# A change to a kernel

A Trainium2 kernel in Tile. Each change is traced through the code before it is run; then its result is given, and at the end why.

## The reference

~~~python
import numpy as np
import jax
import jax.numpy as jnp
def _softmax(x, axis=-1):
    return jax.nn.softmax(x, axis=axis)
def _gelu(x):
    return jax.nn.gelu(x, approximate=True)
def _silu(x):
    return jax.nn.silu(x)
def _sigmoid(x):
    return jax.nn.sigmoid(x)
def _layernorm(x, axis=-1, eps=1e-05):
    m = jnp.mean(x, axis=axis, keepdims=True)
    v = jnp.var(x, axis=axis, keepdims=True)
    return (x - m) / jnp.sqrt(v + eps)
def _scatter_add(tgt, idx, src, axis=0):
    return tgt.at[idx].add(src)
def _segment_sum(src, seg, n):
    return jax.ops.segment_sum(src, seg, n)
kernel_name = 'mk_xattn_seq_d1_seqx_r4_bc1146'
def setup_inputs(seed: int=0):
    np.random.seed(seed)
    _w = jnp.asarray
    def _rec_inputs():
        import jax
        import jax.numpy as jnp
        _rk = jax.random.key(seed)
        x = -0.0003929 + 0.9999 * jax.random.normal(jax.random.fold_in(_rk, 1), (32, 112, 512), jnp.float32)
        _lenS = 112 - jax.random.randint(jax.random.fold_in(_rk, 7), (32,), 0, max(1, 112 // 4) + 1, jnp.int32)
        _lenS2 = 375 - jax.random.randint(jax.random.fold_in(_rk, 8), (32,), 0, max(1, 375 // 4) + 1, jnp.int32)
        _ctx_2048P = jax.random.normal(jax.random.fold_in(_rk, 11), (32, 16, 512), jnp.float32)
        _ctx_2048c = jax.random.dirichlet(jax.random.fold_in(_rk, 511), 0.3 * jnp.ones((16,), jnp.float32), (32, 375))
        _ctx_2048t = jnp.einsum('bsk,bkd->bsd', _ctx_2048c, _ctx_2048P)
        _ctx_2048t = _ctx_2048t * jax.lax.rsqrt(jnp.mean(jnp.square(_ctx_2048t)) + 1e-12) * 0.953939
        ctx_2048 = -8.57375e-05 + 0.999917 * (_ctx_2048t + 0.3 * jax.random.normal(jax.random.fold_in(_rk, 611), (32, 375, 512), jnp.float32))
        _validS = jnp.arange(112)[None, :] < _lenS[:, None]
        _validS2 = jnp.arange(375)[None, :] < _lenS2[:, None]
        _causal = jnp.tril(jnp.ones((112, 112), dtype=bool))
        mask_BxS2_bf1 = jnp.ones((32, 375), dtype=bool)
        return (x, ctx_2048, mask_BxS2_bf1)
    x, ctx_2048, mask_BxS2_bf1 = _rec_inputs()
    def _L0_xattn_setup():
        import jax, jax.numpy as jnp
        import numpy as np
        HIDDEN = 512
        HEADS = 16
        HEAD_DIM = HIDDEN // HEADS
        LN_EPS = 1e-05
        GATE_INIT = 0.5
        def _layer_norm(x, gamma, beta):
            mu = jnp.mean(x, axis=-1, keepdims=True)
            var = jnp.mean(jnp.square(x - mu), axis=-1, keepdims=True)
            return (x - mu) * jax.lax.rsqrt(var + LN_EPS) * gamma + beta
        key = jax.random.key(seed)
        ks = jax.random.split(key, 8)
        B, T_TEXT, T_AUDIO = (4, 512, 375)
        s = 0.02
        return {'hidden_states': jax.random.normal(ks[0], (B, T_TEXT, HIDDEN), jnp.float32), 'audio_kv': jax.random.normal(ks[1], (B, T_AUDIO, HIDDEN), jnp.float32), 'audio_attention_mask': jnp.ones((B, T_AUDIO), dtype=bool), 'Wq': jax.random.normal(ks[2], (HIDDEN, HIDDEN), jnp.float32) * s, 'Wk': jax.random.normal(ks[3], (HIDDEN, HIDDEN), jnp.float32) * s, 'Wv': jax.random.normal(ks[4], (HIDDEN, HIDDEN), jnp.float32) * s, 'Wo': jax.random.normal(ks[5], (HIDDEN, HIDDEN), jnp.float32) * s, 'ln_gamma': jnp.ones((HIDDEN,), jnp.float32), 'ln_beta': jnp.zeros((HIDDEN,), jnp.float32), 'gate': jnp.array([GATE_INIT], jnp.float32)}
    _L0_xattn_all = _L0_xattn_setup()
    _L0_xattn_in = {k: v for k, v in _L0_xattn_all.items() if k in ('Wq', 'Wk', 'Wv', 'Wo', 'ln_gamma', 'ln_beta', 'gate')}
    del _L0_xattn_all
    return {'x': x, 'ctx_2048': ctx_2048, 'mask_BxS2_bf1': mask_BxS2_bf1, 'L0_xattn_Wq': _L0_xattn_in['Wq'], 'L0_xattn_Wk': _L0_xattn_in['Wk'], 'L0_xattn_Wv': _L0_xattn_in['Wv'], 'L0_xattn_Wo': _L0_xattn_in['Wo'], 'L0_xattn_ln_gamma': _L0_xattn_in['ln_gamma'], 'L0_xattn_ln_beta': _L0_xattn_in['ln_beta'], 'L0_xattn_gate': _L0_xattn_in['gate']}
def reference(x, ctx_2048, mask_BxS2_bf1, L0_xattn_Wq, L0_xattn_Wk, L0_xattn_Wv, L0_xattn_Wo, L0_xattn_ln_gamma, L0_xattn_ln_beta, L0_xattn_gate):
    import jax
    import jax.numpy as jnp
    def _L0_xattn_ref(hidden_states, audio_kv, audio_attention_mask, Wq, Wk, Wv, Wo, ln_gamma, ln_beta, gate):
        import jax, jax.numpy as jnp
        import numpy as np
        HIDDEN = 512
        HEADS = 16
        HEAD_DIM = HIDDEN // HEADS
        LN_EPS = 1e-05
        GATE_INIT = 0.5
        def _layer_norm(x, gamma, beta):
            mu = jnp.mean(x, axis=-1, keepdims=True)
            var = jnp.mean(jnp.square(x - mu), axis=-1, keepdims=True)
            return (x - mu) * jax.lax.rsqrt(var + LN_EPS) * gamma + beta
        B, Tt, D = hidden_states.shape
        Ta = audio_kv.shape[1]
        scale = HEAD_DIM ** (-0.5)
        a = _layer_norm(audio_kv, ln_gamma, ln_beta)
        Q = (hidden_states @ Wq.T).reshape(B, Tt, HEADS, HEAD_DIM).transpose(0, 2, 1, 3)
        K = (a @ Wk.T).reshape(B, Ta, HEADS, HEAD_DIM).transpose(0, 2, 1, 3)
        V = (a @ Wv.T).reshape(B, Ta, HEADS, HEAD_DIM).transpose(0, 2, 1, 3)
        scores = jnp.einsum('bhtd,bhsd->bhts', Q, K) * scale
        mask = audio_attention_mask[:, None, None, :]
        scores = jnp.where(mask, scores, jnp.float32(-jnp.inf))
        attn = jax.nn.softmax(scores, axis=-1)
        out = jnp.einsum('bhts,bhsd->bhtd', attn, V)
        out = out.transpose(0, 2, 1, 3).reshape(B, Tt, D)
        out = out @ Wo.T
        return hidden_states + jnp.tanh(gate) * out
    x = _L0_xattn_ref(x, ctx_2048, mask_BxS2_bf1, L0_xattn_Wq, L0_xattn_Wk, L0_xattn_Wv, L0_xattn_Wo, L0_xattn_ln_gamma, L0_xattn_ln_beta, L0_xattn_gate)
    return x
_drawn_inputs = setup_inputs
def setup_inputs(seed=0):
    import zlib
    import numpy as np
    out = dict(_drawn_inputs(seed))
    spreads = {'L0_xattn_ln_gamma': (1.0, 0.6), 'L0_xattn_ln_beta': (0.0, 0.8)}
    factors = {'L0_xattn_Wq': 8.0, 'L0_xattn_Wk': 8.0}
    for name, (base, spread) in spreads.items():
        noise = np.random.default_rng([zlib.crc32(name.encode()), seed]).standard_normal(out[name].shape)
        drawn = base * np.exp(spread * noise) if base else spread * noise
        out[name] = jnp.asarray(drawn.astype(out[name].dtype))
    for name, factor in factors.items():
        out[name] = (out[name] * factor).astype(out[name].dtype)
    return out
~~~

## The kernel

This version passes the check below.

~~~python
import heapq
import math
from contextlib import ExitStack
import concourse.bass as bass
import concourse.tile as tile
from concourse import mybir
from concourse.masks import make_identity
from concourse._compat import with_exitstack
F32 = mybir.dt.float32
F32R = mybir.dt.float32r
F16 = mybir.dt.float16
U32 = mybir.dt.uint32
AF = mybir.ActivationFunctionType
ALU = mybir.AluOpType
AX = mybir.AxisListType
PSUM = bass.MemoryType.PSUM
G = 4
H = 16
HD = 32
KT = 4
NC3 = 3
CP = 125
NAT = 6
CW = 126
NS = NC3 * CW
KP = NS + 2
VP = 2 * HD + 2
BIG = 32768.0
EXP_MASK = 0x7F800000
LOG_TOP = 12.0 * math.log(2.0)
EPS = 1e-5
SQRT_D = math.sqrt(512.0)
@with_exitstack
def xattn_kernel(
    ctx: ExitStack,
    tc: tile.TileContext,
    x: bass.AP,
    cx: bass.AP,
    mask: bass.AP,
    wq: bass.AP,
    wk: bass.AP,
    wv: bass.AP,
    wo: bass.AP,
    gamma: bass.AP,
    beta: bass.AP,
    gate: bass.AP,
    out: bass.AP,
):
    nc = tc.nc
    B, NQ, D = x.shape
    NG = B // G
    GQ = G * NQ
    AW = GQ + 16
    keep = ctx.enter_context(tc.tile_pool(name="keep", bufs=1))
    ps_pj = ctx.enter_context(tc.tile_pool(name="ps_pj", bufs=3, space=PSUM))
    ps_qk = ctx.enter_context(tc.tile_pool(name="ps_qk", bufs=2, space=PSUM))
    ps_mx = ctx.enter_context(tc.tile_pool(name="ps_mx", bufs=2, space=PSUM))
    ps_av = ctx.enter_context(tc.tile_pool(name="ps_av", bufs=1, space=PSUM))
    def kt(shape, dt, name):
        return keep.tile(shape, dt, name=name, tag=name)
    seq = [0]
    queue = []
    clock = [0.0]
    def put(pos, fn, *a):
        seq[0] += 1
        heapq.heappush(queue, (pos, seq[0], fn, a))
    def later(delay, fn, *a):
        put(clock[0] + delay, fn, *a)
    def drain():
        while queue:
            pos, _, fn, a = heapq.heappop(queue)
            clock[0] = pos
            fn(*a)
    def nm(s):
        seq[0] += 1
        return f"{s}_{seq[0]}"
    def bank():
        return ps_pj.tile([128, 512], F32, name=nm("pj"), tag="pj")
    ident = kt([128, 128], F32, "ident")
    wT = {}
    for w in "kvqo":
        wT[w] = (kt([128, KT, D], F32R, f"w{w}h"), kt([128, KT, D], F32R, f"w{w}l"))
    bk = kt([128, KT], F32, "bk")
    bv = kt([128, KT], F32, "bv")
    qmx = kt([128, 1], F32, "qmx")
    tg = kt([128, 1], F32, "tg")
    mbias = kt([128, NC3, B], F32, "mbias")
    mrow = kt([B, KP], F16, "mrow")
    kst_all = kt([128, 2, H, KP], F16, "kst")
    qst_all = kt([128, 3, H, NQ], F16, "qst")
    vct_all = kt([128, 2, NC3, H, VP], F16, "vct")
    at_all = kt([128, 2, NAT, AW], F16, "at")
    kst = [kst_all[:, i] for i in range(2)]
    qst = [qst_all[:, i] for i in range(3)]
    vct = [vct_all[:, i] for i in range(2)]
    ath = [at_all[:, 0, i] for i in range(NAT)]
    atl = [at_all[:, 1, i] for i in range(NAT)]
    aTh = kt([128, KT, NC3, CW], F32R, "aTh")
    aTl = kt([128, KT, NC3, CW], F32R, "aTl")
    khi = kt([128, KT, KP], F16, "khi")
    klo = kt([128, KT, KP], F16, "klo")
    x_pool = ctx.enter_context(tc.tile_pool(name="x_pool", bufs=1))
    cx_pool = ctx.enter_context(tc.tile_pool(name="cx_pool", bufs=2))
    def load_ctx(b):
        t = cx_pool.tile([128, NC3, D], F32, name=nm("cx"), tag="cx")
        src = cx[b].rearrange("(p c) f -> p c f", c=NC3)
        nc.sync.dma_start(out=t[0:112], in_=src[0:112])
        nc.sync.dma_start(out=t[112:CP], in_=src[112:CP])
        return t
    st = {}
    def load_next(b):
        st["cx", b] = load_ctx(b)
    w_pool = ctx.enter_context(tc.tile_pool(name="w_pool", bufs=2))
    xt_pool = ctx.enter_context(tc.tile_pool(name="xt_pool", bufs=1))
    q_pool = ctx.enter_context(tc.tile_pool(name="q_pool", bufs=2))
    mhalf = kt([128, NC3], F32, "mhalf")
    half = kt([128, KT], F32, "half")
    def ln(b, gap=1.2, lag=2.0):
        t = st["cx", b]
        s6 = w_pool.tile([128, NC3, 6], F32, name=nm("s6"), tag="s6")
        mv = w_pool.tile([128, NC3, 2], F32, name=nm("mv"), tag="mv")
        rs = w_pool.tile([128, NC3], F32, name=nm("rs"), tag="rs")
        ve = w_pool.tile([128, NC3], F32, name=nm("ve"), tag="ve")
        def stats(c):
            ins = nc.vector.bn_stats(out=s6[:CP, c], in_=t[:CP, c])
            if b in (1, 2):
                tc.keep_in_program_order(ins)
            nc.vector.bn_aggr(out=mv[:CP, c], in_=s6[:CP, c])
        def rstd():
            nc.gpsimd.tensor_scalar(out=ve[:CP], in0=mv[:CP, :, 1], scalar1=EPS, scalar2=None, op0=ALU.add)
            nc.gpsimd.tensor_tensor(rs[:CP], ve[:CP], mhalf[:CP], op=ALU.pow)
        def norm(c):
            nc.vector.tensor_scalar(
                out=t[:CP, c],
                in0=t[:CP, c],
                scalar1=mv[:CP, c, 0:1],
                scalar2=rs[:CP, c : c + 1],
                op0=ALU.subtract,
                op1=ALU.mult,
            )
        for c in range(NC3):
            later(gap * c, stats, c)
            later(gap * (c + 3) + lag, norm, c)
        later(gap * 2 + 0.1, rstd)
    def t_chunk(b, c):
        t = st["cx", b]
        p = bank()
        for k in range(KT):
            nc.tensor.transpose(p[:, 128 * k : 128 * k + CP], t[:CP, c, 128 * k : 128 * k + 128], ident[:CP, :CP])
        pv = p.rearrange("p (k s) -> p k s", k=KT)[:, :, 0:CP]
        hi, lo = aTh[:, :, c, 0:CP], aTl[:, :, c, 0:CP]
        later(0.5, lambda: nc.scalar.copy(hi, pv))
        later(1.3, lambda: nc.vector.tensor_tensor(lo, pv, hi, op=ALU.subtract))
    def split3(p, lhs, rhs, data_left=True):
        pairs = ((0, 0), (0, 1), (1, 0)) if data_left else ((0, 0), (1, 0), (0, 1))
        fns = []
        for i, (a, b) in enumerate(pairs):
            for k in range(KT):
                first, last = i == 0 and k == 0, i == 2 and k == KT - 1
                fns.append((lhs(a, k), rhs(b, k), first, last))
        for l, r, f, s in fns:
            nc.tensor.matmul(p, l, r, start=f, stop=s)
    def k_proj(b, m):
        p = bank()
        a = (aTh, aTl)
        split3(
            p[:, :NS],
            lambda i, k: wT["k"][i][:, k, 128 * m : 128 * m + 128],
            lambda i, k: a[i][:, k].rearrange("p c s -> p (c s)"),
            data_left=False,
        )
        pv, hi, lo, bi = p[:, :NS], khi[:, m, 0:NS], klo[:, m, 0:NS], bk[:, m : m + 1]
        later(2.0, lambda: nc.scalar.activation(hi, pv, AF.Identity, bias=bi))
        later(
            2.8,
            lambda: nc.vector.scalar_tensor_tensor(
                out=lo, in0=pv, scalar=bi, in1=hi, op0=ALU.add, op1=ALU.subtract
            ),
        )
    def q_load(g):
        t = x_pool.tile([128, G, D], F32, name=nm("x"), tag="x")
        nc.sync.dma_start(out=t[:NQ], in_=x[G * g : G * g + G].rearrange("b q f -> q b f"))
        st["x", g] = t
    def over(t, off, n=KT):
        d = "a b c d"[: 2 * len(t.shape) - 3]
        f = t.rearrange(f"p {d} -> p ({d})")
        return f[:, off : off + 2 * n * D].bitcast(F32).rearrange("p (m i) -> p m i", m=n)
    nat = {
        "k": over(qst_all, 0),
        "q": over(kst_all, H * KP),
        "v": over(vct_all, 2 * NC3 * H * VP - 2 * KT * D),
        "o": over(at_all, 0),
    }
    def load_perm(t, w):
        for j in range(4):
            nc.sync.dma_start(
                out=t[32 * j : 32 * j + 32],
                in_=w[128 * j : 128 * j + 128].rearrange("(m d) i -> d m i", d=HD),
            )
    def load_nat(t, w):
        nc.sync.dma_start(out=t, in_=w.rearrange("(m p) i -> p m i", p=128))
    def spread_max(dst, col):
        p = bank()
        n = col.shape[0]
        nc.tensor.matmul(p[:, :n], col.broadcast_to([n, 128]), ident[:n, :n], start=True, stop=True)
        later(0.5, lambda: nc.vector.tensor_reduce(out=dst, in_=p[:, :n], axis=AX.X, op=ALU.max))
    def pow2(dst, src):
        nc.vector.tensor_scalar(
            out=dst.bitcast(U32), in0=src.bitcast(U32), scalar1=EXP_MASK, scalar2=None, op0=ALU.bitwise_and
        )
    def k_stack(b, j):
        t = kst[b % 2]
        if j == 0:
            nc.sync.dma_start(out=t[96:97], in_=mrow[b : b + 1].unsqueeze(1).broadcast_to([1, H, KP]))
        for r, s in ((0, khi), (64, khi), (32, klo)):
            nc.sync.dma_start(out=t[r : r + 32, 4 * j : 4 * j + 4], in_=s[32 * j : 32 * j + 32])
    def v_proj(b, c):
        p = bank()
        a = (aTh, aTl)
        split3(
            p[:CP],
            lambda i, k: a[i][:, k, c, 0:CP],
            lambda i, k: wT["v"][i][:, k],
        )
        v = vct[b % 2]
        pv = p[:CP].rearrange("p (h d) -> p h d", h=H)
        hi, lo = v[:CP, c, :, 0:HD], v[:CP, c, :, HD + 1 : VP - 1]
        later(2.7, lambda: nc.scalar.copy(hi, pv))
        later(3.5, lambda: nc.vector.tensor_tensor(lo, pv, hi, op=ALU.subtract))
    def q_scale(g, norm=False):
        t = st["x", g]
        ax = w_pool.tile([128, G + 1], F32, name=nm("ax"), tag="ax")
        d = q_pool.tile([128, 1], F32, name=nm("d"), tag="d")
        sc = q_pool.tile([128, 1], F32, name=nm("sc"), tag="sc", bufs=3)
        def top(i):
            if norm:
                sq = ps_qk.tile([128, D], F32, name=nm("sq"), tag="qk")
                nc.scalar.activation(sq[:NQ], t[:NQ, i], AF.Square, accum_out=ax[:NQ, i : i + 1])
                return
            nc.vector.tensor_reduce(
                out=ax[:NQ, i : i + 1], in_=t[:NQ, i], axis=AX.X, op=ALU.max, apply_absolute_value=True
            )
        def tops():
            nc.vector.tensor_reduce(out=ax[:NQ, G : G + 1], in_=ax[:NQ, 0:G], axis=AX.X, op=ALU.max)
            spread_max(d, ax[:NQ, G : G + 1])
        def fin():
            if norm:
                nc.gpsimd.tensor_tensor(d, d, half[:, 0:1], op=ALU.pow)
                nc.vector.tensor_scalar(out=d, in0=d, scalar1=1.0 / SQRT_D, scalar2=None, op0=ALU.mult)
            nc.vector.tensor_scalar(out=d, in0=d, scalar1=qmx, scalar2=1e-30, op0=ALU.mult, op1=ALU.max)
            pow2(sc, d)
            nc.vector.tensor_scalar(out=d, in0=sc, scalar1=1.0 / 1024.0, scalar2=None, op0=ALU.mult)
            nc.vector.reciprocal(d, d)
            nc.vector.tensor_scalar(
                out=sc, in0=sc, scalar1=1.0 / (1024.0 * math.sqrt(HD)), scalar2=None, op0=ALU.mult
            )
        for i in range(G):
            later(0.6 * i, top, i)
        later(2.5, tops)
        later(3.4, fin)
        st["d", g] = d
        st["sc", g] = sc
        st["xT", g] = tuple(xt_pool.tile([128, KT, GQ], F32R, name=nm("xT"), tag=f"xT{i}") for i in range(2))
        st["q", g] = tuple(q_pool.tile([128, G, KT, NQ], F16, name=nm("q"), tag=f"q{i}") for i in range(2))
    def q_trans(g, k):
        t = st["x", g]
        hi, lo = st["xT", g]
        p = bank()
        for i in range(G):
            nc.tensor.transpose(
                p[:, NQ * i : NQ * i + NQ], t[:NQ, i, 128 * k : 128 * k + 128], ident[:NQ, :NQ]
            )
        later(0.5, lambda: nc.scalar.copy(hi[:, k], p[:, :GQ]))
        later(1.3, lambda: nc.vector.tensor_tensor(lo[:, k], p[:, :GQ], hi[:, k], op=ALU.subtract))
    def q_proj(g, m):
        p = bank()
        xT = st["xT", g]
        split3(
            p[:, :GQ],
            lambda i, k: wT["q"][i][:, k, 128 * m : 128 * m + 128],
            lambda i, k: xT[i][:, k],
            data_left=False,
        )
        hi, lo = st["q", g]
        d = st["d", g]
        pv = p[:, :GQ].rearrange("p (b q) -> p b q", b=G)
        later(2.4, lambda: nc.scalar.activation(hi[:, :, m], pv, AF.Copy, scale=d))
        later(
            3.2,
            lambda: nc.vector.scalar_tensor_tensor(
                out=lo[:, :, m], in0=pv, scalar=d, in1=hi[:, :, m], op0=ALU.mult, op1=ALU.subtract
            ),
        )
    def q_stack(b):
        g, i = divmod(b, G)
        hi, lo = st["q", g]
        t = qst[b % 3]
        for r, s in ((0, hi), (32, hi), (64, lo)):
            for j in range(4):
                nc.sync.dma_start(out=t[r : r + 32, 4 * j : 4 * j + 4], in_=s[32 * j : 32 * j + 32, i])
    def max_head(b, h):
        if h == 0:
            st["M", b] = w_pool.tile([128, H], F32, name=nm("M"), tag="M")
        p = ps_mx.tile([128, 512], F32, name=nm("mx"), tag="mx")
        nc.tensor.matmul(p[:NQ, :NS], qst[b % 3][:97, h], kst[b % 2][:97, h, 0:NS], start=True, stop=True)
        m = st["M", b][:NQ, h : h + 1]
        later(0.3, lambda: nc.vector.tensor_reduce(out=m, in_=p[:NQ, :NS], axis=AX.X, op=ALU.max))
    def max_rows(b):
        p = bank()
        nc.tensor.transpose(p[:H, :NQ], st["M", b][:NQ], ident[:NQ, :NQ])
        mm = w_pool.tile([H, 2, NQ], F16, name=nm("mm"), tag="mm")
        t = qst[b % 3]
        def rows():
            nc.vector.tensor_scalar(out=mm[:, 0], in0=p[:H, :NQ], scalar1=-1.0 / BIG, scalar2=None, op0=ALU.mult)
            nc.vector.scalar_tensor_tensor(
                out=mm[:, 1], in0=mm[:, 0], scalar=-BIG, in1=p[:H, :NQ], op0=ALU.mult, op1=ALU.subtract
            )
            for r in range(2):
                nc.sync.dma_start(out=t[97 + r : 98 + r], in_=mm[:, r])
        later(0.3, rows)
    def at_slot(b, g, c):
        return (3 * (4 * b + g) + c) % NAT
    def qk(b, g, c):
        p = ps_qk.tile([128, 512], F32, name=nm("qk"), tag="qk")
        k, q = kst[b % 2], qst[b % 3]
        for i in range(4):
            h = 4 * g + i
            nc.tensor.matmul(
                p[:, NQ * i : NQ * i + NQ], k[:99, h, CW * c : CW * c + 128], q[:99, h], start=True, stop=True
            )
        s = at_slot(b, g, c)
        e = e_pool.tile([128, D], F32, name=nm("e"), tag="e")
        sc = st["sc", b // G][:CP]
        bi = mbias[:CP, c, b : b + 1]
        hi, lo = ath[s][:CP, :GQ], atl[s][:CP, :GQ]
        later(0.3, lambda: nc.scalar.activation(e[:CP, :GQ], p[:CP, :GQ], AF.Exp, bias=bi, scale=sc))
        later(0.9, lambda: nc.scalar.activation(hi, p[:CP, :GQ], AF.Exp, bias=bi, scale=sc))
        later(1.7, lambda: nc.gpsimd.tensor_tensor(lo, e[:CP, :GQ], hi, op=ALU.subtract))
    def av(b, g):
        if g == 0:
            st["o", b] = o_pool.tile([128, H, HD], F32, name=nm("o"), tag="o")
        p = ps_av.tile([128, 4, VP], F32, name=nm("av"), tag="av")
        v = vct[b % 2]
        for i in range(4):
            h = 4 * g + i
            for c in range(NC3):
                s = at_slot(b, g, c)
                nc.tensor.matmul(
                    p[:, i, 0 : VP - 1], ath[s][:CP, NQ * i : NQ * i + 128], v[:CP, c, h, 0 : VP - 1],
                    start=c == 0, stop=False, skip_group_check=True,
                )
            for c in range(NC3):
                s = at_slot(b, g, c)
                nc.tensor.matmul(
                    p[:, i, 0 : HD + 1], atl[s][:CP, NQ * i : NQ * i + 128], v[:CP, c, h, 0 : HD + 1],
                    start=False, stop=c == 2, skip_group_check=True,
                )
        t = w_pool.tile([128, 4, HD], F32, name=nm("t"), tag="t")
        u = w_pool.tile([128, 4, HD], F32, name=nm("u"), tag="u", bufs=1)
        r = w_pool.tile([128, 4, 1], F32, name=nm("r"), tag="r")
        o = st["o", b][:NQ, 4 * g : 4 * g + 4]
        def evac():
            nc.vector.reciprocal(r[:NQ], p[:NQ, :, HD : HD + 1])
            nc.vector.tensor_tensor(u[:NQ], p[:NQ, :, 0:HD], t[:NQ], op=ALU.add)
            nc.vector.tensor_tensor(o, u[:NQ], r[:NQ].broadcast_to([NQ, 4, HD]), op=ALU.mult)
        later(0.8, lambda: nc.scalar.copy(t[:NQ], p[:NQ, :, HD + 1 : VP - 1]))
        later(1.3, evac)
    def o_trans(b):
        xf = w_pool.tile([128, D], F32, name=nm("xf"), tag="xf")
        nc.sync.dma_start(out=xf[:NQ], in_=x[b])
        st["xf", b] = xf
        p = bank()
        o = st["o", b].rearrange("p h d -> p (h d)")
        for k in range(KT):
            nc.tensor.transpose(p[:, NQ * k : NQ * k + NQ], o[:NQ, 128 * k : 128 * k + 128], ident[:NQ, :NQ])
        oT = tuple(o_pool.tile([128, KT, NQ], F32R, name=nm("oT"), tag=f"oT{i}") for i in range(2))
        st["oT", b] = oT
        def his():
            for k in range(KT):
                nc.scalar.activation(oT[0][:, k], p[:, NQ * k : NQ * k + NQ], AF.Identity, bias=bv[:, k : k + 1])
        def los():
            for k in range(KT):
                nc.vector.scalar_tensor_tensor(
                    out=oT[1][:, k],
                    in0=p[:, NQ * k : NQ * k + NQ],
                    scalar=bv[:, k : k + 1],
                    in1=oT[0][:, k],
                    op0=ALU.add,
                    op1=ALU.subtract,
                )
        later(0.5, his)
        later(1.6, los)
    def o_proj(b):
        p = bank()
        oT = st["oT", b]
        split3(p[:NQ], lambda i, k: oT[i][:, k], lambda i, k: wT["o"][i][:, k])
        xf = st["xf", b]
        def fin():
            nc.vector.scalar_tensor_tensor(
                out=xf[:NQ], in0=p[:NQ], scalar=tg[:NQ], in1=xf[:NQ], op0=ALU.mult, op1=ALU.add
            )
            nc.sync.dma_start(out=out[b], in_=xf[:NQ])
        later(2.8, fin)
    e_pool = ctx.enter_context(tc.tile_pool(name="e_pool", bufs=3))
    with tc.tile_pool(name="prep", bufs=1) as prep:
        bb = over(at_all, 2 * KT * D, 1)[:, 0]
        g4 = prep.tile([2 * KT, 128], F32, name="g4")
        gT = prep.tile([128, 2 * KT], F32, name="gT")
        gmx = prep.tile([128, 1], F32, name="gmx")
        mk = prep.tile([B, CP * NC3], mybir.dt.uint8, name="mk")
        mf = prep.tile([B, NC3, CW], F32, name="mf")
        gt = prep.tile([128, 1], F32, name="gt")
        rbig = prep.tile([1, KP], F16, name="rbig")
        rone = prep.tile([1, KP], F16, name="rone")
        def small(name, n=KT):
            return prep.tile([128, n], F32, name=name)
        ss = {w: small(f"ss_{w}") for w in "kqv"}
        rn = {w: small(f"rn_{w}") for w in "kqv"}
        up = {w: small(f"up_{w}") for w in "kv"}
        dn = {w: small(f"dn_{w}") for w in "kv"}
        gm = small("gm", 1)
        bm = small("bm", 1)
        ones = small("ones", 1)
        sb = small("sb")
        bias = {"k": bk, "v": bv}
        def norm_a(w, m, sq):
            nc.scalar.activation(sq, nat[w][:, m], AF.Square, accum_out=ss[w][:, m : m + 1])
        def norm_v(w, m, sq):
            nc.vector.scalar_tensor_tensor(
                out=sq, in0=nat[w][:, m], scalar=1.0, in1=nat[w][:, m], op0=ALU.mult, op1=ALU.mult,
                accum_out=ss[w][:, m : m + 1],
            )
        def norms(w):
            nc.gpsimd.tensor_scalar(out=ss[w], in0=ss[w], scalar1=1e-30, scalar2=None, op0=ALU.max)
            nc.gpsimd.tensor_tensor(rn[w], ss[w], half, op=ALU.pow)
        def dot(w, m):
            t = e_pool.tile([128, D], F32, name=nm("dot"), tag="e")
            nc.gpsimd.tensor_tensor(t, nat[w][:, m], bb, op=ALU.mult)
            later(
                1.5,
                lambda: nc.scalar.activation(t, t, AF.Copy, accum_out=bias[w][:, m : m + 1]),
            )
        def factors(w):
            nc.vector.tensor_scalar(out=rn[w], in0=rn[w], scalar1=gmx, scalar2=1e-30, op0=ALU.mult, op1=ALU.max)
            pow2(dn[w], rn[w])
            nc.vector.tensor_scalar(out=dn[w], in0=dn[w], scalar1=1.0 / 1024.0, scalar2=None, op0=ALU.mult)
            nc.vector.reciprocal(up[w], dn[w])
        def scale_v(w, m, by):
            nc.vector.tensor_scalar(
                out=nat[w][:, m], in0=nat[w][:, m], scalar1=by[:, m : m + 1], scalar2=None, op0=ALU.mult
            )
        def scale_a(w, m, by):
            nc.scalar.activation(nat[w][:, m], nat[w][:, m], AF.Copy, scale=by[:, m : m + 1])
        def turn_raw(w, k, rows):
            hi, lo = wT[w][0][:, k], wT[w][1][:, k]
            p = bank()
            for m in range(KT):
                nc.tensor.transpose(p[:, 128 * m : 128 * m + 128], nat[w][:, m, 128 * k : 128 * k + 128], ident)
            s = rows[:, k : k + 1]
            t = e_pool.tile([128, D], F32, name=nm("raw"), tag="e")
            later(0.5, lambda: nc.scalar.activation(t, p, AF.Copy, scale=s))
            later(1.0, lambda: nc.scalar.activation(hi, p, AF.Copy, scale=s))
            later(1.6, lambda: nc.gpsimd.tensor_tensor(lo, t, hi, op=ALU.subtract))
        def turn(w, k, rows=None):
            hi, lo = wT[w][0][:, k], wT[w][1][:, k]
            p = bank()
            for m in range(KT):
                nc.tensor.transpose(p[:, 128 * m : 128 * m + 128], nat[w][:, m, 128 * k : 128 * k + 128], ident)
            if rows is None:
                later(0.5, lambda: nc.scalar.copy(hi, p))
                later(1.1, lambda: nc.vector.tensor_tensor(lo, p, hi, op=ALU.subtract))
            else:
                s = rows[:, k : k + 1]
                later(0.5, lambda: nc.scalar.activation(hi, p, AF.Copy, scale=s))
                later(
                    1.1,
                    lambda: nc.vector.scalar_tensor_tensor(
                        out=lo, in0=p, scalar=s, in1=hi, op0=ALU.mult, op1=ALU.subtract
                    ),
                )
        def gamma_cols():
            p = bank()
            nc.tensor.transpose(p[:, : 2 * KT], g4, ident[: 2 * KT, : 2 * KT])
            nc.vector.tensor_copy(gT, p[:, : 2 * KT])
            nc.vector.tensor_reduce(out=gm, in_=gT[:, :KT], axis=AX.X, op=ALU.max, apply_absolute_value=True)
            nc.vector.scalar_tensor_tensor(
                out=sb, in0=gT[:, KT:], scalar=1.0, in1=gT[:, KT:], op0=ALU.mult, op1=ALU.mult, accum_out=bm
            )
            q = bank()
            nc.tensor.matmul(q[:, :128], gm.broadcast_to([128, 128]), ident, start=True, stop=True)
            nc.tensor.matmul(q[:, 128:129], bm.broadcast_to([128, 128]), ones, start=True, stop=True)
            def total():
                nc.vector.tensor_reduce(out=gmx, in_=q[:, :128], axis=AX.X, op=ALU.max)
                nc.vector.tensor_scalar(out=bm, in0=q[:, 128:129], scalar1=1e-30, scalar2=None, op0=ALU.max)
                nc.gpsimd.tensor_tensor(bm, bm, half[:, 0:1], op=ALU.pow)
                nc.vector.scalar_tensor_tensor(
                    out=gmx, in0=gmx, scalar=SQRT_D, in1=bm, op0=ALU.mult, op1=ALU.add
                )
            later(0.5, total)
        def q_bound():
            nc.vector.tensor_reduce(out=qmx, in_=rn["q"], axis=AX.X, op=ALU.max)
            spread_max(qmx, qmx)
            later(0.6, lambda: nc.vector.tensor_scalar(out=qmx, in0=qmx, scalar1=SQRT_D, scalar2=None, op0=ALU.mult))
        def masks():
            nc.vector.memset(mf, 0.0)
            nc.vector.tensor_copy(mf[:, :, 0:CP], mk.rearrange("b (p c) -> b c p", c=NC3))
            nc.vector.memset(mrow, 0.0)
            nc.vector.tensor_scalar(
                out=mrow[:, 0:NS].rearrange("b (c p) -> b c p", c=NC3),
                in0=mf,
                scalar1=BIG,
                scalar2=-BIG,
                op0=ALU.mult,
                op1=ALU.add,
            )
            p = bank()
            for c in range(NC3):
                nc.tensor.transpose(p[:CW, c * B : c * B + B], mf[:, c], ident[:B, :B])
            nc.vector.tensor_scalar(
                out=mbias[:CW],
                in0=p[:CW, : NC3 * B].rearrange("p (c b) -> p c b", c=NC3),
                scalar1=1e30,
                scalar2=-1e30,
                op0=ALU.mult,
                op1=ALU.add,
            )
            nc.vector.tensor_scalar(out=mbias[:CW], in0=mbias[:CW], scalar1=LOG_TOP, scalar2=None, op0=ALU.add)
        def const_rows():
            for t in qst:
                nc.sync.dma_start(out=t[96:97], in_=rbig[:, 0:NQ].unsqueeze(1).broadcast_to([1, H, NQ]))
            for t in kst:
                nc.sync.dma_start(out=t[97:98], in_=rbig.unsqueeze(1).broadcast_to([1, H, KP]))
                nc.sync.dma_start(out=t[98:99], in_=rone.unsqueeze(1).broadcast_to([1, H, KP]))
        def pads():
            nc.gpsimd.memset(khi[:, :, NS:KP], 0.0)
            nc.gpsimd.memset(klo[:, :, NS:KP], 0.0)
            nc.gpsimd.memset(vct_all[:, :, :, :, HD : HD + 1], 1.0)
        with tc.manual_schedule():
            make_identity(nc, ident)
            nc.gpsimd.memset(half, 0.5)
            nc.gpsimd.memset(ones, 1.0)
            nc.gpsimd.memset(mhalf, -0.5)
            nc.gpsimd.memset(aTh[:, :, :, CP:CW].bitcast(F32), 0.0)
            nc.gpsimd.memset(aTl[:, :, :, CP:CW].bitcast(F32), 0.0)
            nc.gpsimd.memset(rbig, BIG)
            nc.gpsimd.memset(rone, 1.0)
            nc.scalar.activation(tg, half[:, 0:1], AF.Exp)
            nc.sync.dma_start(out=g4[:KT], in_=gamma.rearrange("(k p) -> k p", p=128))
            nc.sync.dma_start(out=g4[KT:], in_=beta.rearrange("(k p) -> k p", p=128))
            load_perm(nat["k"], wk)
            load_next(0)
            nc.sync.dma_start(out=bb, in_=beta.partition_broadcast(128))
            load_perm(nat["q"], wq)
            q_load(0)
            nc.sync.dma_start(out=mk, in_=mask)
            nc.sync.dma_start(out=gt, in_=gate.partition_broadcast(128))
            load_nat(nat["v"], wv)
            if B > 1:
                load_next(1)
            load_nat(nat["o"], wo)
            sq = [ps_qk.tile([128, D], F32, name=nm("sq"), tag="qk") for _ in range(2)]
            put(3.5, gamma_cols)
            put(5.0, norm_a, "k", 0, sq[0])
            put(5.6, norm_a, "k", 1, sq[0])
            put(5.0, norm_v, "k", 2, sq[1])
            put(5.6, norm_v, "k", 3, sq[1])
            put(6.5, norms, "k")
            put(7.0, ln, 0, 0.6, 0.8)
            put(8.9, factors, "k")
            put(9.0, scale_v, "k", 0, up["k"])
            put(9.0, scale_a, "k", 1, up["k"])
            put(9.1, scale_v, "k", 2, up["k"])
            put(9.1, scale_a, "k", 3, up["k"])
            for k in range(KT):
                put(10.5 + 0.5 * k, turn, "k", k, gT)
                put(12.2 + 0.6 * k, dot, "k", k)
            for c in range(NC3):
                put(11.2 + 0.6 * c, t_chunk, 0, c)
            drain()
        put(16.9, lambda: nc.vector.tensor_tensor(bk, bk, up["k"], op=ALU.mult))
        for m in range(KT):
            put(15.5 + 1.92 * m, k_proj, 0, m)
            put(15.5 + 0.4 * m, scale_v, "q", m, dn["k"])
            put(15.9 + 0.6 * m, norm_a, "q", m, sq[0])
        put(18.4, norms, "q")
        put(20.0, q_bound)
        put(17.5, q_scale, 0, True)
        for k in range(KT):
            put(18.7 + 1.0 * k, turn, "q", k)
        for k in range(KT):
            put(21.7 + 0.4 * k, q_trans, 0, k)
        for m in range(KT):
            put(24.4 + 2.3 * m, q_proj, 0, m)
            put(22.0 + 0.6 * m, dot, "v", m)
            put(22.0 + 0.6 * m, norm_a, "v", m, sq[1])
        put(24.5, norms, "v")
        put(26.0, factors, "v")
        for m in range(KT):
            put(26.5 + 0.4 * m, scale_v, "v", m, up["v"])
        put(28.2, lambda: nc.vector.tensor_tensor(bv, bv, up["v"], op=ALU.mult))
        for k in range(KT):
            put(28.8 + 0.8 * k, turn, "v", k, gT)
        put(32.0, pads)
        put(23.0, const_rows)
        put(34.0, masks)
        put(34.0, lambda: nc.scalar.activation(tg, gt, AF.Tanh))
        for k in range(KT):
            put(36.0 + 0.5 * k, turn_raw, "o", k, dn["v"])
        put(38.0, lambda: nc.gpsimd.memset(at_all[:, :, :, GQ:AW], 0.0))
        drain()
    o_pool = ctx.enter_context(tc.tile_pool(name="o_pool", bufs=1))
    if NG > 1:
        q_load(1)
    if B > 2:
        load_next(2)
    L = 30.4
    for t in range(B):
        z = t * L
        if t:
            for m in range(KT):
                put(z + 2.57 * m, k_proj, t, m)
        for j in range(4):
            put(z + 12.0 + 2.0 * j, k_stack, t, j)
        put(z + 1.0, q_stack, t)
        for c in range(NC3):
            put(z + 10.3 + 4.1 * c, v_proj, t, c)
            if t + 1 < B:
                put(z + 13.8 + 4.1 * c, t_chunk, t + 1, c)
        for h in range(H):
            put(z + 17.0 + 1.55 * h, max_head, t, h)
        put(z + 42.2, max_rows, t)
        if t + 1 < B:
            put(z + 3.0, ln, t + 1)
        if t + 3 < B:
            put(z + 23.0, load_next, t + 3)
        g, r = divmod(t, G)
        g += 1
        if g < NG:
            if r == 0:
                put(z + 0.3, q_scale, g)
                for k in range(KT):
                    put(z + 2.58 + 2.57 * k, q_trans, g, k)
            if r == 1 and g + 1 < NG:
                put(z + 23.1, q_load, g + 1)
            put(z + 26.3, q_proj, g, r)
        for hg in range(4):
            for c in range(NC3):
                put(z + 46.0 + 2.0 * (3 * hg + c), qk, t, hg, c)
            put(z + 46.0 + 6.0 * hg + 7.6, av, t, hg)
        put(z + 2 * L + 15.0, o_trans, t)
        put(z + 2 * L + 22.8, o_proj, t)
    drain()
_INS = (
    "x",
    "ctx_2048",
    "mask_BxS2_bf1",
    "L0_xattn_Wq",
    "L0_xattn_Wk",
    "L0_xattn_Wv",
    "L0_xattn_Wo",
    "L0_xattn_ln_gamma",
    "L0_xattn_ln_beta",
    "L0_xattn_gate",
)
def kernel(**inputs):
    import numpy as _np
    import concourse.bacc as _bacc
    from concourse.bass_utils import run_bass_kernel_spmd as _run
    nc = _bacc.Bacc("TRN2", target_bir_lowering=False, num_devices=1)
    arrays, args = {}, []
    for name in _INS:
        a = _np.ascontiguousarray(inputs[name])
        if a.dtype == _np.bool_:
            a = a.view(_np.uint8)
        arrays[f"in_{name}_dram"] = a
        args.append(nc.dram_tensor(f"in_{name}_dram", a.shape, mybir.dt.from_np(a.dtype), kind="ExternalInput").ap())
    shape = tuple(inputs["x"].shape)
    args.append(nc.dram_tensor("out_0_dram", shape, F32, kind="ExternalOutput").ap())
    with tile.TileContext(nc, schedule_with_timeline_sim=True) as tc:
        xattn_kernel(tc, *args)
    r = _run(nc, [arrays], core_ids=[0])
    return r.results[0]["out_0_dram"]
~~~

## The check

Each version is built for the chip and then run in the instruction-level simulator with its race detector on. The run must end, and the outputs must be finite and agree with the reference within bounds. A version can fail by a data race, a semaphore race, a deadlock, NaN or inf, wrong values, a read of memory that it has not written, or a refusal by the build. The simulator fills memory that was never written with NaN and refuses most reads of bytes that still belong to an earlier tile. Tile gives a tile its slot at its first write; tiles of one tag take their slots in the order in which the code first writes them, while other ready work may be reordered; a deadlock over slots is found when the kernel is built.

## Change 1, to the kernel above

~~~diff
--- before.py
+++ after.py
@@ -200,7 +200,7 @@
     def load_nat(t, w):
         nc.sync.dma_start(out=t, in_=w.rearrange("(m p) i -> p m i", p=128))
     def spread_max(dst, col):
-        p = bank()
+        p = ps_av.tile([128, 512], F32, name=nm("sp"), tag="av")
         n = col.shape[0]
         nc.tensor.matmul(p[:, :n], col.broadcast_to([n, 128]), ident[:n, :n], start=True, stop=True)
         later(0.5, lambda: nc.vector.tensor_reduce(out=dst, in_=p[:, :n], axis=AX.X, op=ALU.max))
@@ -227,16 +227,12 @@
         hi, lo = v[:CP, c, :, 0:HD], v[:CP, c, :, HD + 1 : VP - 1]
         later(2.7, lambda: nc.scalar.copy(hi, pv))
         later(3.5, lambda: nc.vector.tensor_tensor(lo, pv, hi, op=ALU.subtract))
-    def q_scale(g, norm=False):
+    def q_scale(g, lag=2.5):
         t = st["x", g]
         ax = w_pool.tile([128, G + 1], F32, name=nm("ax"), tag="ax")
         d = q_pool.tile([128, 1], F32, name=nm("d"), tag="d")
         sc = q_pool.tile([128, 1], F32, name=nm("sc"), tag="sc", bufs=3)
         def top(i):
-            if norm:
-                sq = ps_qk.tile([128, D], F32, name=nm("sq"), tag="qk")
-                nc.scalar.activation(sq[:NQ], t[:NQ, i], AF.Square, accum_out=ax[:NQ, i : i + 1])
-                return
             nc.vector.tensor_reduce(
                 out=ax[:NQ, i : i + 1], in_=t[:NQ, i], axis=AX.X, op=ALU.max, apply_absolute_value=True
             )
@@ -244,9 +240,6 @@
             nc.vector.tensor_reduce(out=ax[:NQ, G : G + 1], in_=ax[:NQ, 0:G], axis=AX.X, op=ALU.max)
             spread_max(d, ax[:NQ, G : G + 1])
         def fin():
-            if norm:
-                nc.gpsimd.tensor_tensor(d, d, half[:, 0:1], op=ALU.pow)
-                nc.vector.tensor_scalar(out=d, in0=d, scalar1=1.0 / SQRT_D, scalar2=None, op0=ALU.mult)
             nc.vector.tensor_scalar(out=d, in0=d, scalar1=qmx, scalar2=1e-30, op0=ALU.mult, op1=ALU.max)
             pow2(sc, d)
             nc.vector.tensor_scalar(out=d, in0=sc, scalar1=1.0 / 1024.0, scalar2=None, op0=ALU.mult)
@@ -256,8 +249,8 @@
             )
         for i in range(G):
             later(0.6 * i, top, i)
-        later(2.5, tops)
-        later(3.4, fin)
+        later(lag, tops)
+        later(lag + 0.9, fin)
         st["d", g] = d
         st["sc", g] = sc
         st["xT", g] = tuple(xt_pool.tile([128, KT, GQ], F32R, name=nm("xT"), tag=f"xT{i}") for i in range(2))
@@ -339,7 +332,8 @@
     def av(b, g):
         if g == 0:
             st["o", b] = o_pool.tile([128, H, HD], F32, name=nm("o"), tag="o")
-        p = ps_av.tile([128, 4, VP], F32, name=nm("av"), tag="av")
+        p = ps_av.tile([128, 512], F32, name=nm("av"), tag="av")
+        p = p[:, : 4 * VP].rearrange("p (i v) -> p i v", i=4)
         v = vct[b % 2]
         for i in range(4):
             h = 4 * g + i
@@ -436,9 +430,11 @@
         def dot(w, m):
             t = e_pool.tile([128, D], F32, name=nm("dot"), tag="e")
             nc.gpsimd.tensor_tensor(t, nat[w][:, m], bb, op=ALU.mult)
-            later(
-                1.5,
-                lambda: nc.scalar.activation(t, t, AF.Copy, accum_out=bias[w][:, m : m + 1]),
+            later(4.0, lambda: nc.scalar.activation(t, t, AF.Copy, accum_out=bias[w][:, m : m + 1]))
+        def dot_v(w, m):
+            nc.vector.scalar_tensor_tensor(
+                out=sq[1], in0=nat[w][:, m], scalar=1.0, in1=bb, op0=ALU.mult, op1=ALU.mult,
+                accum_out=bias[w][:, m : m + 1],
             )
         def factors(w):
             nc.vector.tensor_scalar(out=rn[w], in0=rn[w], scalar1=gmx, scalar2=1e-30, op0=ALU.mult, op1=ALU.max)
@@ -547,8 +543,8 @@
             nc.scalar.activation(tg, half[:, 0:1], AF.Exp)
             nc.sync.dma_start(out=g4[:KT], in_=gamma.rearrange("(k p) -> k p", p=128))
             nc.sync.dma_start(out=g4[KT:], in_=beta.rearrange("(k p) -> k p", p=128))
+            load_next(0)
             load_perm(nat["k"], wk)
-            load_next(0)
             nc.sync.dma_start(out=bb, in_=beta.partition_broadcast(128))
             load_perm(nat["q"], wq)
             q_load(0)
@@ -559,54 +555,65 @@
                 load_next(1)
             load_nat(nat["o"], wo)
             sq = [ps_qk.tile([128, D], F32, name=nm("sq"), tag="qk") for _ in range(2)]
+            def warm(n):
+                p = ps_mx.tile([128, 512], F32, name=nm("warm"), tag="mx")
+                for _ in range(n):
+                    nc.tensor.matmul(p[:, :128], ident, ident, start=True, stop=True)
             put(3.5, gamma_cols)
-            put(5.0, norm_a, "k", 0, sq[0])
-            put(5.6, norm_a, "k", 1, sq[0])
-            put(5.0, norm_v, "k", 2, sq[1])
-            put(5.6, norm_v, "k", 3, sq[1])
-            put(6.5, norms, "k")
-            put(7.0, ln, 0, 0.6, 0.8)
-            put(8.9, factors, "k")
-            put(9.0, scale_v, "k", 0, up["k"])
-            put(9.0, scale_a, "k", 1, up["k"])
-            put(9.1, scale_v, "k", 2, up["k"])
-            put(9.1, scale_a, "k", 3, up["k"])
+            put(5.0, ln, 0, 0.7, 1.2)
+            put(5.1, warm, 12)
+            for m in range(3):
+                put(8.7 + 0.65 * m, norm_a, "k", m, sq[0])
+            put(9.7, norm_v, "k", 3, sq[1])
+            put(10.8, norms, "k")
+            for m in range(3):
+                put(10.3 + 0.6 * m, dot_v, "k", m)
+            put(12.1, factors, "k")
+            put(12.7, scale_v, "k", 0, up["k"])
+            put(12.7, scale_a, "k", 1, up["k"])
+            put(13.1, scale_v, "k", 2, up["k"])
+            put(13.3, scale_a, "k", 3, up["k"])
+            for c in range(NC3):
+                put(10.4 + 0.5 * c, t_chunk, 0, c)
+            put(12.4, warm, 6)
             for k in range(KT):
-                put(10.5 + 0.5 * k, turn, "k", k, gT)
-                put(12.2 + 0.6 * k, dot, "k", k)
-            for c in range(NC3):
-                put(11.2 + 0.6 * c, t_chunk, 0, c)
+                put(13.9 + 0.5 * k, turn, "k", k, gT)
+            put(17.9, dot_v, "k", 3)
+            put(18.5, lambda: nc.vector.tensor_tensor(bk, bk, up["k"], op=ALU.mult))
+            for m in range(KT):
+                put(16.9 + 1.95 * m, k_proj, 0, m)
+                put(18.6 + 0.4 * m, scale_v, "q", m, dn["k"])
+                put(19.0 + 0.65 * m, norm_a, "q", m, sq[0])
+                put(17.5 + 1.2 * m, dot, "v", m)
+            put(20.3, q_scale, 0, 5.0)
+            put(22.0, norms, "q")
+            put(23.6, q_bound)
+            put(20.75, turn, "q", 0)
+            put(22.65, turn, "q", 1)
+            put(23.1, turn, "q", 2)
+            put(24.65, turn, "q", 3)
+            put(22.7, q_trans, 0, 0)
+            put(23.2, q_trans, 0, 1)
+            put(24.7, q_trans, 0, 2)
+            put(25.1, q_trans, 0, 3)
+            put(23.0, const_rows)
+            for m in range(KT):
+                put(26.5 + 2.3 * m, q_proj, 0, m)
+                put(25.6 + 0.65 * m, norm_a, "v", m, sq[1])
+                put(29.7 + 0.4 * m, scale_v, "v", m, up["v"])
+            put(28.0, norms, "v")
+            put(29.0, factors, "v")
+            put(31.3, lambda: nc.vector.tensor_tensor(bv, bv, up["v"], op=ALU.mult))
+            for k in range(KT):
+                put((31.15, 31.2, 33.45, 33.5)[k], turn, "v", k, gT)
+            put(34.0, pads)
             drain()
-        put(16.9, lambda: nc.vector.tensor_tensor(bk, bk, up["k"], op=ALU.mult))
-        for m in range(KT):
-            put(15.5 + 1.92 * m, k_proj, 0, m)
-            put(15.5 + 0.4 * m, scale_v, "q", m, dn["k"])
-            put(15.9 + 0.6 * m, norm_a, "q", m, sq[0])
-        put(18.4, norms, "q")
-        put(20.0, q_bound)
-        put(17.5, q_scale, 0, True)
+        masks()
+        nc.scalar.activation(tg, gt, AF.Tanh)
         for k in range(KT):
-            put(18.7 + 1.0 * k, turn, "q", k)
-        for k in range(KT):
-            put(21.7 + 0.4 * k, q_trans, 0, k)
-        for m in range(KT):
-            put(24.4 + 2.3 * m, q_proj, 0, m)
-            put(22.0 + 0.6 * m, dot, "v", m)
-            put(22.0 + 0.6 * m, norm_a, "v", m, sq[1])
-        put(24.5, norms, "v")
-        put(26.0, factors, "v")
-        for m in range(KT):
-            put(26.5 + 0.4 * m, scale_v, "v", m, up["v"])
-        put(28.2, lambda: nc.vector.tensor_tensor(bv, bv, up["v"], op=ALU.mult))
-        for k in range(KT):
-            put(28.8 + 0.8 * k, turn, "v", k, gT)
-        put(32.0, pads)
-        put(23.0, const_rows)
-        put(34.0, masks)
-        put(34.0, lambda: nc.scalar.activation(tg, gt, AF.Tanh))
-        for k in range(KT):
-            put(36.0 + 0.5 * k, turn_raw, "o", k, dn["v"])
-        put(38.0, lambda: nc.gpsimd.memset(at_all[:, :, :, GQ:AW], 0.0))
+            turn_raw("o", k, dn["v"])
+            drain()
+        nc.gpsimd.memset(at_all[:, :, :, GQ:AW], 0.0)
         drain()
     o_pool = ctx.enter_context(tc.tile_pool(name="o_pool", bufs=1))
     if NG > 1:
@@ -619,18 +626,19 @@
         if t:
             for m in range(KT):
                 put(z + 2.57 * m, k_proj, t, m)
+        f = z if t else -10.0
         for j in range(4):
-            put(z + 12.0 + 2.0 * j, k_stack, t, j)
-        put(z + 1.0, q_stack, t)
+            put(f + 12.0 + 2.0 * j, k_stack, t, j)
+        put(f + 1.0, q_stack, t)
         for c in range(NC3):
-            put(z + 10.3 + 4.1 * c, v_proj, t, c)
+            put(f + 10.3 + 4.1 * c, v_proj, t, c)
             if t + 1 < B:
-                put(z + 13.8 + 4.1 * c, t_chunk, t + 1, c)
+                put(f + 13.8 + 4.1 * c, t_chunk, t + 1, c)
         for h in range(H):
             put(z + 17.0 + 1.55 * h, max_head, t, h)
         put(z + 42.2, max_rows, t)
         if t + 1 < B:
-            put(z + 3.0, ln, t + 1)
+            put(f + 3.0, ln, t + 1)
         if t + 3 < B:
             put(z + 23.0, load_next, t + 3)
         g, r = divmod(t, G)
~~~

### Trace

1. The hunks in order.
- `spread_max` takes its tile from `ps_av`, tag `av`, instead of `pj`.
- `q_scale` loses the squared-norm path and gains `lag`; `tops` runs at `lag` and `fin` at `lag + 0.9`.
- `av` allocates [128, 512] and views 4*66 columns of it.
- `dot` delays its ScalarE sum to 4.0; `dot_v` is new, with scratch `sq[1]` (PSUM tag `qk`).
- `load_next(0)` moves ahead of Wk's load.
- The preparation is re-timed and mostly moved into `manual_schedule`; `warm` is new, on tag `mx`. `masks`, `turn_raw` and the `at_all` memset follow it.
- In the main loop, `f = -10.0` at t = 0 moves `k_stack`, `q_stack`, `v_proj`, `t_chunk(1)` and `ln(1)` earlier.

2. `spread_max` and `av`. A [128, 512] F32 tile is 2048 bytes, one bank; `ps_av` has one slot, and the pools total 3+2+2+1 = 8 banks. `q_bound` at 23.6 writes it and reduces at 24.1. The `q_scale` tile is written at 25.3 and reduced at 25.8. The two do not hold the slot together. In `av`, `p[:, : 4 * VP]` is 264 columns, the same bank and indices as before.

3. `q_scale(0, 5.0)` at 20.3. The `top` calls are at 20.3, 20.9, 21.5 and 22.1, `tops` at 25.3, `fin` at 26.2. `fin` reads `qmx`, which `q_bound` writes at 23.6, 24.1 and 24.2. `q_proj(0, 0)` at 26.5 reads `d` at 28.9, so the new scale exists by then. Removing the norm form only swaps a 2-norm for a max magnitude, the form used for g > 0.

4. Is the k bias still right? `dot_v` for m = 0..2 runs at 10.3, 10.9, 11.5, before the scaling at 12.7 and later; m = 3 runs at 17.9, after `scale_v` at 13.3, so `bk[:, 3]` gets `up` twice at 18.5. In the printed kernel every k dot ran after scaling (12.2 against 9.0), so all four had it twice. A bias shared by all keys of a head adds one number per query, which softmax cancels. Row norms near 3.6 and `gmx` near 150 give `up` about 2, so fp16 stays in range. Harmless.

5. Does the fourth v dot deadlock on the `e` slots? The dots are at 17.5, 18.7, 19.9, 21.1, and the first ScalarE reader is at 21.5, so the fourth write precedes the first release in code. GpSimd then waits for ScalarE. ScalarE's work before 21.5 is mostly k norms and scales, q norms, and copies of `turn` and `k_proj`; none needs a GpSimd instruction after the fourth dot. There is no cycle. The old manual block had such an order too: `turn("k", 2)` at 11.5 took a fourth bank before the read at 11.6.

6. The `pj` banks, three slots. Allocations are k_proj 16.9, 18.85, turn q0 20.75, k_proj 20.8, q1 22.65, q_trans 22.7, k_proj 22.75, q2 23.1, q_trans 23.2. The k_proj at 22.75 waits for the VectorE read of k_proj(0,2) at 23.6. The `q_bound` reduce of `rn["q"]` on VectorE needs GpSimd's `norms` at 22.0, not a later TensorE instruction. Turn q2 needs the reads at 23.15 and 23.75, q_trans 1 those at 23.2 and 24.0; both depend on TensorE work already issued. Later, `turn("v", 1)` at 31.2 waits for q_proj 1's read at 32.0, with only the `bv` product ahead. No cycle appears.

7. The overlays, one at a time. `nat["k"]` is elements 0..4095 of `qst_all`. `nat["q"]` starts at H*KP = 6080 of `kst_all` and ends at 10176; `kst[1]` spans 6080..12159, so Wq lies wholly in `kst[1]`. `nat["v"]` is 2240..6335 of `vct_all`. `nat["o"]` is 0..4095 and `bb` 4096..5119 of `at_all`.

8. Who overwrites `nat["q"]`, and when? `const_rows` does `for t in kst:` with `out=t[97:98]` from `rbig` and `out=t[98:99]` from `rone`, over all H*KP elements. It is put at 23.0. Readers of `nat["q"]`: `scale_v` 18.6 to 19.8, `norm_a` 19.0 to 20.95, `turn("q", 0)` at 20.75, `turn("q", 1)` at 22.65, `turn("q", 2)` at 23.1, `turn("q", 3)` at 24.65. The heap pops by position, so `const_rows` is emitted before the last two. Formerly all four turns were at 18.7 to 21.7, before 23.0. Dependencies follow code order, so the two transposes wait for these DMAs and read their result.

9. What do they read? fp16 32768 is 0x7800, so each F32 in partition 97 is 0x78007800, about 1.04e34; partition 98 holds 0x3C003C00, about 0.0078. `turn("q", 2)` and `turn("q", 3)` cover input columns 256..511 of every m. The transpose against the identity keeps 1e34 in its own column. So `wT["q"][0][:, 2:4, 128*m + 97]` is 1e34 for m = 0..3, and column 98 is wrong as well.

10. In `q_proj(g, m)`, output partition 97 sums 256 values of x times 1e34, around 1e35, finite in fp32. `d` comes from norms taken before the overwrite (`norm_a` ended at 20.95), so it is an ordinary power of two. The fp16 write `hi[:, :, m]` gets about 1e35 times `d`, far above 65504, so it becomes infinite; `lo` subtracts it, giving the opposite infinity. Partition 97 is j = 3, d = 1, hence heads 12..15. `max_head` forms inf*khi + inf*klo - inf*khi, which is NaN, for every batch.

11. The other overlays. `const_rows` also writes `qst` row 96, after the last read of `nat["k"]` at 17.9. `pads` at 34.0 writes `vct_all` after `turn("v", 3)` at 33.5. `at_all` is cleared after the `turn_raw` reads of `nat["o"]`, and `bb` was last read at 21.1.

12. The early t = 0 work. `v_proj(0, c)` is at 0.3, 4.4, 8.5 and `t_chunk(1, c)` at 3.8, 7.9, 12.0, so each chunk of `aTh` is read before it is replaced. `ln(1)` normalises chunk 0 at -1.4 and chunk 2 at 1.0, ahead of its transposes. `k_stack(0)` at 2 to 8 reads keys finished in preparation. This reordering closes.

13. One fault was found, and it is fixed by code order on every schedule: the constant rows land in Wq before half of its transposes. It would be finite wrong values only if the fp16 conversion clamped; the Trainium skill does not say that it does. The forecast is infinity, then NaN, on the way to the output.

Verdict before the run: it produces NaN or inf (chance of passing: 3 in 100).

### Result

The version produced NaN or inf.

~~~text
NonfiniteError: q_140_338 has 448 nonfinite elements, 0.78125%
~~~

## Trying a fix

Steps 8 to 10 found it: 448 is G times NQ, and 0.78125% is one partition in 128, hence partition 97 of one `q_140_338` write. The repair can emit `const_rows` after `turn("q", 3)` at 24.65 and before the main loop; moving that one position suffices.

~~~diff
--- before.py
+++ after.py
@@ -597,5 +597,5 @@
             put(24.7, q_trans, 0, 2)
             put(25.1, q_trans, 0, 3)
-            put(23.0, const_rows)
+            put(25.0, const_rows)
             for m in range(KT):
                 put(26.5 + 2.3 * m, q_proj, 0, m)
~~~

At 25.0 all four q transposes have been emitted, so the constant DMAs wait for them instead of feeding them. `nat["k"]` is last read at 17.9, and no reader of rows 96 to 98 runs before the main loop. No tile or slot is added, and no other sync DMA follows in the manual block. The remaining risk is a fault elsewhere in the re-timed preparation that the infinity hid; steps 4 to 7 and 11 to 12 found none. Chance of passing: 90 in 100.

The patched version passed the check.

The pass confirms that the order of `const_rows` and the q turns was the fault, and that no second one was hidden from this check; the patched version was not run on a chip. The move cures it and keeps the whole change. It gives up only the earlier place of the constant DMAs. Only those of `kst[1]` had to move, since `nat["q"]` lies wholly there; the `qst` and `kst[0]` ones could have stayed at 23.0. The single runs prove no other hunk alone.

## Why change 1 failed

The rule, from the code: the bytes of an overlay must not be overwritten with other data before their last reader, and Tile's dependencies follow the emitted order. Before the change only positions protected these lines: the last q turn stood at 21.7 and `const_rows` at 23.0. A chip would be harmed too: the emitted order itself destroys the weights, whatever its fp16 overflow gives.

The trace in hindsight. The forecast was right, by the right cause. Steps 7 and 8 decided it, and steps 9 and 10 gave the arithmetic. One detail is false: step 4 names `scale_v` at 13.3 for the fourth index, but the code puts `scale_a` there (`put(13.3, scale_a, "k", 3, up["k"])`). Step 5's list of ScalarE work also leaves out the copies of `t_chunk`. Neither changes a conclusion, since the scaling still precedes the dot at 17.9 and those copies need no GpSimd instruction after the fourth dot. The result settles the doubt in step 13: the simulator's fp16 conversion did not clamp. The NaN that step 10 derives in `max_head` was not reached. The doubled k bias factor of step 4, called harmless, is also in the patched version, which passed. It shares the slot orders of steps 5 and 6 as well, and it built and ended.

To carry over. When work is re-timed in a kernel whose staging data overlays later buffers, list for each overlay every reader and every writer of the underlying tile with its new position, and check that each writer of other data to the same bytes comes after their last reader.
